# A change to a kernel

A Trainium2 kernel in raw Bass. Each change is traced through the code before it is run; then its result is given, and at the end why.

## The inputs

The reference program's inputs, by name, type and shape:

~~~text
L0_attn_X: float32 [2, 2048, 512]
L0_attn_ln_g: float32 [512]
L0_attn_ln_b: float32 [512]
L0_attn_Wq: float32 [512, 512]
L0_attn_bq: float32 [512]
L0_attn_Wk: float32 [512, 512]
L0_attn_bk: float32 [512]
L0_attn_Wv: float32 [512, 512]
L0_attn_bv: float32 [512]
L0_attn_Wo: float32 [512, 512]
L0_attn_bo: float32 [512]
L0_ffn_gate_up_packed: int32 [2816, 64]
L0_ffn_gate_up_scales: float16 [4, 2816]
L0_ffn_down_packed: int32 [512, 176]
L0_ffn_down_scales: float16 [11, 512]
~~~

## The kernel

This version passes the check below.

~~~python
import concourse.bass as bass
import concourse.mybir as mybir
F32 = mybir.dt.float32
F32R = mybir.dt.float32r
F16 = mybir.dt.float16
BF16 = mybir.dt.bfloat16
I32 = mybir.dt.int32
U16 = mybir.dt.uint16
ALU = mybir.AluOpType
ACT = mybir.ActivationFunctionType
AX = mybir.AxisListType
B, S, D, H, DH = 2, 2048, 512, 16, 32
T = B * S
I = 1408
IC = I // 128
KC = D // 128
NT = T // 512
SC = float(1.0 / (32.0 ** 0.5))
NEG = -1.0e30
BASE = 16512
C0 = 7936
WD0 = C0 + 45056
A0 = C0 + 90112
X0 = A0 + 45056
H0 = X0 + 32768
XB0 = H0 + 20480
XR0 = XB0 + 8192
QS0 = A0
KP0 = C0 + 65536
LAG = 9
class Lane:
    def __init__(self, nc, name):
        self.nc, self.name = nc, name
        self.items, self.seen = [], {}
        self.phase = 0
        self.fresh()
    def fresh(self):
        self.sem = self.nc.alloc_semaphore(f"{self.name}{self.phase}")
        self.key = f"{self.name}{self.phase}"
        self.phase += 1
        self.n = 0
    def need(self, *toks):
        for t in toks:
            if t is None:
                continue
            key, sem, value = t
            if self.seen.get(key, 0) >= value:
                continue
            self.seen[key] = value
            self.items.append(lambda e, sem=sem, value=value: e.wait_ge(sem, value))
    def do(self, fn, *toks, sig=True):
        self.need(*toks)
        if not sig:
            self.items.append(fn)
            return None
        self.n += 1
        sem = self.sem
        self.items.append(lambda e: fn(e).then_inc(sem, 1))
        return (self.key, sem, self.n)
    def last(self):
        return (self.key, self.sem, self.n) if self.n else None
    def run(self, e):
        for f in self.items:
            f(e)
class Dma:
    N = 32
    def __init__(self, nc, sp):
        self.sp = sp
        self.sems = [nc.alloc_semaphore(f"dma{i}") for i in range(self.N)]
        self.count = [0] * self.N
        self.i = 0
    def go(self, dst, src, *toks):
        k = self.i % self.N
        self.i += 1
        sem = self.sems[k]
        if self.count[k]:
            self.sp.need((f"dma{k}", sem, self.count[k]))
        self.count[k] += 16
        self.sp.need(*toks)
        self.sp.items.append(lambda e: e.dma_start(dst, src).then_inc(sem, 16))
        return (f"dma{k}", sem, self.count[k])
class Prog:
    def __init__(self, nc, a):
        self.nc, self.a = nc, a
        self.pe, self.dve, self.act = Lane(nc, "pe"), Lane(nc, "dve"), Lane(nc, "act")
        self.pool, self.sp = Lane(nc, "pool"), Lane(nc, "sp")
        self.lanes = [self.pe, self.dve, self.act, self.pool, self.sp]
        self.dma = Dma(nc, self.sp)
        self.nuid = 0
    def at(self, shape, dt, off):
        self.nuid += 1
        return self.nc.alloc_sbuf_tensor_at(f"sb{self.nuid}", list(shape), dt, offset=BASE + off)
    def meet(self, skip, pe):
        count = list(self.dma.count)
        for key, _, value in skip:
            k = int(key[3:])
            count[k] = min(count[k], value - 16)
        toks = [ln.last() for ln in self.lanes]
        toks += [(f"dma{k}", self.dma.sems[k], c) for k, c in enumerate(count) if c > 0]
        for ln in self.lanes:
            ln.need(*(toks if pe is None or ln is not self.pe else pe))
        for ln in self.lanes:
            ln.fresh()
    def mm(self, out, l, r, st, sp, *toks, sig=False):
        return self.pe.do(lambda e: e.matmul(out, l, r, start=st, stop=sp), *toks, sig=sig)
    def tr(self, out, x, ident, *toks, sig=False):
        return self.pe.do(lambda e: e.transpose(out, x, ident), *toks, sig=sig)
    def af(self, out, x, func, *toks, **kw):
        return self.act.do(lambda e: e.activation(out, x, func, **kw), *toks)
    def tt(self, ln, out, x, y, op, *toks):
        return ln.do(lambda e: e.tensor_tensor(out, x, y, op), *toks)
    def ts(self, ln, out, x, s1, s2, op0, op1, *toks):
        if op1 is None:
            return ln.do(lambda e: e.tensor_scalar(out, x, s1, None, op0), *toks)
        return ln.do(lambda e: e.tensor_scalar(out, x, s1, s2, op0, op1), *toks)
    def stt(self, out, x, s, y, op0, op1, *toks):
        return self.dve.do(lambda e: e.scalar_tensor_tensor(out, x, s, y, op0, op1), *toks)
    def cp(self, ln, out, x, *toks):
        return ln.do(lambda e: e.tensor_copy(out, x), *toks)
    def rsqrt_steps(self, out, x, scale, eps, mult, w, *toks):
        v, g, t = w[:, 0, :], w[:, 1, :], w[:, 2, :]
        d = self.dve
        k = self.ts(d, v, x, scale / mult ** 2, eps / mult ** 2, ALU.mult, ALU.add, *toks)
        yield k
        k = self.ts(d, t.bitcast(I32), v.bitcast(I32), 1, None, ALU.logical_shift_right, None, k)
        yield k
        k = self.ts(d, g.bitcast(I32), t.bitcast(I32), -1.0, float(0x5F3759DF), ALU.mult, ALU.add, k)
        yield k
        for n in range(3):
            k = self.tt(d, t, g, g, ALU.mult, k)
            yield k
            k = self.stt(t, t, -0.5, v, ALU.mult, ALU.mult, k)
            yield k
            k = self.stt(out if n == 2 else g, t, 1.5, g, ALU.add, ALU.mult, k)
            yield k
    def rsqrt(self, *args):
        return list(self.rsqrt_steps(*args))[-1]
def constants(p):
    o = 0
    def take(shape, dt, size):
        nonlocal o
        t = p.at(shape, dt, o)
        o += (size + 31) // 32 * 32
        return t
    p.idf = take([128, 128], F32, 512)
    p.idh = take([128, 128], F16, 256)
    p.idb = take([128, 128], BF16, 256)
    p.mS = take([128, 128], BF16, 256)
    p.mT = take([128, 128], BF16, 256)
    p.ones = take([128, 32], F32, 128)
    p.two14 = take([128, 4], F32, 16)
    p.st = take([128, 4, 6], F32, 96)
    p.mv = take([128, 4, 2], F32, 32)
    p.rs = take([128, 4], F32, 32)
    p.w4 = take([128, 3, 4], F32, 48)
    p.ss = take([128, 4], F32, 32)
    p.r4 = take([128, 4], F32, 32)
    p.w5 = take([128, 3, 4], F32, 48)
    p.st2 = take([128, 4, 6], F32, 96)
    p.mv2 = take([128, 4, 2], F32, 32)
    p.rs2 = take([128, 4], F32, 32)
    p.bias = take([128, 4, 4], F32, 64)
    p.bvb = take([128, 512], F32, 2048)
    p.bob = take([128, 512], F32, 2048)
    p.sg = take([128, 22, 4], F32, 352)
    p.sd = take([128, 4, 11], F32, 176)
    p.junk = take([128, 512], BF16, 1024)
    assert o <= C0
    a, pool = p.a, p.pool
    k0 = pool.do(lambda e: e.memset(p.idf[:, :], 0.0))
    k1 = pool.do(lambda e: e.memset(p.mS[:, :], 0.0))
    k2 = pool.do(lambda e: e.memset(p.mT[:, :], 0.0))
    pool.do(lambda e: e.memset(p.ones[:, :], 1.0))
    pool.do(lambda e: e.memset(p.two14[:, :], 16384.0))
    p.kid = pool.do(lambda e: e.affine_select(out=p.idf[:, :], in_=p.idf[:, :], compare_op=ALU.not_equal, fill=1.0,
                                              base=0, pattern=[[-1, 128]], channel_multiplier=1), k0)
    pool.do(lambda e: e.affine_select(out=p.mS[:, :], in_=p.mS[:, :], compare_op=ALU.is_ge, fill=NEG,
                                      base=0, pattern=[[-1, 128]], channel_multiplier=1), k1)
    pool.do(lambda e: e.affine_select(out=p.mT[:, :], in_=p.mT[:, :], compare_op=ALU.is_ge, fill=NEG,
                                      base=0, pattern=[[1, 128]], channel_multiplier=-1), k2)
    p.cp(pool, p.idh[:, :], p.idf[:, :], p.kid)
    p.cp(pool, p.idb[:, :], p.idf[:, :], p.kid)
    p.marks = p.at([32, 4, 512], F16, H0)
    p.kmarks = pool.do(lambda e: e.memset(p.marks[:, :, :], 0.0))
    for s in range(2):
        p.kmarks = pool.do(lambda e, s=s: e.affine_select(
            out=p.marks[:, :, :], in_=p.marks[:, :, :], compare_op=ALU.not_equal, fill=1.0, base=-4 * s,
            pattern=[[-1, 4], [0, 512]], channel_multiplier=1), p.kmarks)
def attention_vectors(p):
    a = p.a
    rows = p.at([16, 128], F32, XR0 + 7168)
    ks = [p.dma.go(rows[4 * n:4 * n + 4, :], a[f"L0_attn_{name}"].rearrange("(c p) -> c p", p=128))
          for n, name in enumerate(("ln_g", "ln_b", "bq", "bk"))]
    p.dma.go(p.bvb[:, :], a["L0_attn_bv"].partition_broadcast(128))
    p.dma.go(p.bob[:, :], a["L0_attn_bo"].partition_broadcast(128))
    p.kdk = [p.dma.go(p.dk.rearrange("p (j r s) -> p j r s", j=4, r=4)[:, :, r, :], p.marks[:, :, :], p.kmarks)
             for r in range(4)]
    def turn():
        k = p.tr(p.b[7][:, 0:16], rows[:, :], p.idf[0:16, 0:16], *ks, sig=True)
        k = p.cp(p.dve, p.bias[:, :, :].rearrange("p a b -> p (a b)"), p.b[7][:, 0:16], k)
        return p.ts(p.dve, p.bias[:, 2, :], p.bias[:, 2, :], SC, None, ALU.mult, None, k)
    return turn
def psum(p):
    p.bank = [p.nc.alloc_psum_tensor(f"ps{i}", [128, 512], F32) for i in range(2)]
    p.pair = [p.nc.alloc_psum_tensor(f"pp{i}", [128, 2, 512], F32) for i in range(3)]
    p.b = [p.bank[0][:, :], p.bank[1][:, :]] + [p.pair[i][:, n, :] for i in range(3) for n in range(2)]
def ffn_memory(p):
    p.wg = p.at([128, IC, KC, 2, 128], F32R, C0)
    p.wd = p.at([128, IC, 2, D], F32R, WD0)
    p.x1 = [p.at([128, KC, 512], F32R, X0 + 16384 * i) for i in range(2)]
    p.x2 = [p.at([128, KC, 512], F32R, X0 + 16384 * i + 8192) for i in range(2)]
    p.acc = [[p.at([128, 512], F32, A0 + 6144 * u + 2048 * i) for i in range(3)] for u in range(2)]
    p.tmp = [p.at([128, 512], F32, A0 + 12288 + 2048 * i) for i in range(2)]
    p.ysb = [p.at([128, 512], F32, A0 + 16384 + 2048 * i) for i in range(4)]
    p.h1 = [p.at([128, 512], F32R, H0 + 2048 * i) for i in range(3)]
    p.h2 = [p.at([128, 512], F32R, H0 + 6144 + 2048 * i) for i in range(3)]
    p.sil = [p.at([128, 512], F32, H0 + 12288 + 2048 * i) for i in range(2)]
    p.h = [p.at([128, 512], F32, H0 + 16384 + 2048 * i) for i in range(2)]
    p.xb = [p.at([128, 512], F32, XB0 + 2048 * i) for i in range(4)]
    p.xr = [p.at([128, 512], F32, XR0 + 2048 * i) for i in range(4)]
class Dequant:
    def __init__(self, p):
        self.p = p
        a, dve = p.a, p.dve
        o = X0 + 16384
        self.pk = p.at([128, IC, 192], I32, o)
        self.v = p.at([128, 4, 768], U16, o + 8448)
        self.w32 = [p.at([128, 4, 128], F32, XR0 + 2048 * i) for i in range(2)]
        self.t1 = [p.at([128, 384], U16, XR0 + 4096 + 1536 * i) for i in range(2)]
        sc16 = p.at([11, 2816 + 512], F16, A0 + 24576 + 13312)
        sc32 = p.at([11, 2816 + 512], F32, A0 + 24576)
        gu = a["L0_ffn_gate_up_packed"].rearrange("(u i p) w -> u p i w", u=2, p=128)
        ks1 = p.dma.go(sc16[0:4, 0:2816], a["L0_ffn_gate_up_scales"])
        ks2 = p.dma.go(sc16[0:11, 2816:3328], a["L0_ffn_down_scales"])
        self.kpk = [p.dma.go(self.pk[:, :, 64 * u:64 * u + 64], gu[u]) for u in range(2)]
        dn = a["L0_ffn_down_packed"].rearrange("(h p) (i w) -> h p i w", p=128, w=16)
        self.kpk += [p.dma.go(self.pk[:, :, 128 + 16 * h:144 + 16 * h], dn[h]) for h in range(4)]
        c1 = p.af(sc32[0:4, 0:2816], sc16[0:4, 0:2816], ACT.Copy, ks1)
        c2 = p.af(sc32[0:11, 2816:3328], sc16[0:11, 2816:3328], ACT.Copy, ks2, scale=16384.0)
        for t in range(22):
            k1 = p.tr(p.b[4][:, 4 * t:4 * t + 4], sc32[0:4, 128 * t:128 * t + 128], p.idf[0:4, 0:4], p.kid, c1,
                      sig=t == 21)
        for t in range(4):
            k2 = p.tr(p.b[5][:, 11 * t:11 * t + 11], sc32[0:11, 2816 + 128 * t:2944 + 128 * t], p.idf[0:11, 0:11], c2,
                      sig=t == 3)
        self.e1 = p.af(p.sg[:, :, :].rearrange("p a b -> p (a b)"), p.b[4][:, 0:88], ACT.Copy, k1)
        self.e2 = p.af(p.sd[:, :, :].rearrange("p a b -> p (a b)"), p.b[5][:, 0:44], ACT.Copy, k2)
        self.two14 = p.two14[:, :].unsqueeze(2).unsqueeze(3).broadcast_to([128, 4, 32, 4])
        self.t_free = [None, None]
        self.v_free = [None, None]
        self.w_free = [None, None]
        self.n = 0
        self.kd = {}
    def decode(self, i):
        p, dve = self.p, self.p.dve
        half = slice(384 * (i % 2), 384 * (i % 2) + 384)
        u = self.pk[:, :, :].rearrange("p a b -> p (a b)").bitcast(U16)[:, 384 * i:384 * i + 384]
        pend, done = [], None
        for m in range(5):
            if m < 4:
                t, v = self.t1[m % 2], self.v[:, m, half]
                p.ts(dve, t[:, :], u, 12 - 4 * m, 0x8000, ALU.logical_shift_left, ALU.bitwise_and, self.t_free[m % 2],
                     *self.kpk)
                yield
                sh = 9 - 4 * m
                op = ALU.logical_shift_left if sh >= 0 else ALU.logical_shift_right
                k = p.ts(dve, v, u, abs(sh), 0x0E00, op, ALU.bitwise_and, self.v_free[i % 2])
                pend.append((m, t, v, k))
                yield
            if m >= 1:
                j, t, v, k = pend.pop(0)
                done = self.t_free[j % 2] = p.tt(dve, v, v, t[:, :], ALU.bitwise_or, k)
                if m == 4:
                    self.kd[i] = (384 * (i % 2), done)
                yield
    def scaled(self, i, part):
        p = self.p
        at, k = self.kd[i]
        v = self.v[:, :, at + 128 * part:at + 128 * part + 128].bitcast(F16).rearrange("p b (g q) -> p g q b", g=4)
        s = self.two14 if part < 2 else p.sd[:, :, i].unsqueeze(2).unsqueeze(3).broadcast_to([128, 4, 32, 4])
        r = self.n % 2
        self.n += 1
        w = self.w32[r]
        k = p.tt(p.pool, w[:, :, :].rearrange("p g (q b) -> p g q b", b=4), v, s, ALU.mult, k, self.e2, p.kid,
                 self.w_free[r])
        self.v_free[i % 2] = k
        return r, k
    def turned(self, i, part, r, kw, bk, free):
        p = self.p
        for g in range(4):
            k = p.tr(bk[:, 128 * g:128 * g + 128], self.w32[r][:, g, :], p.idf[:, :], kw, free, sig=g == 3)
        self.w_free[r] = k
        if part < 2:
            return p.af(p.wg[:, i, :, part, :], bk.rearrange("p (g o) -> p g o", g=4), ACT.Copy, k)
        k = p.af(p.wd[:, i, 0, :], bk, ACT.Copy, k)
        return p.tt(p.dve, p.wd[:, i, 1, :], bk, p.wd[:, i, 0, :], ALU.subtract, k)
def weight_pieces(p):
    out = []
    for i in range(IC):
        row = [(p.wg[:, i, :, :, :].rearrange("p a b c -> p (a b c)").bitcast(F32), p.dg[i])]
        row += [(p.wd[:, i, :, :].rearrange("p a b -> p (a b)").bitcast(F32), p.dd[i])]
        out.append(row)
    return out
def ffn(p, src, dst, src_done, dst_done, dequantize=False, loaded=None, ahead=None, start=None, settle=()):
    pe, dve, act, pool = p.pe, p.dve, p.act, p.pool
    ring, Y = p.b[0:4], p.b[4:8]
    srcv = src.rearrange("(n t p) d -> n t p d", t=4, p=128)
    dstv = dst.rearrange("(n t p) d -> n t p d", t=4, p=128)
    pieces = weight_pieces(p)
    xb_free, x_free, x_ready, kx = [None] * 4, [None, None], {}, {}
    ring_free, nring = [None] * 4, [0]
    acc_free, tmp_free = [[None] * 3, [None] * 3], [None] * 2
    sil_free, h_free, hh_free, h_ready = [None] * 2, [None] * 2, [None] * 3, {}
    y_free, ysb_free, xr_free, kr = [None] * 4, [None] * 4, [None] * 4, {}
    last = {"mv": None, "r4": None, "turned": None}
    ky, later = [None] * 4, []
    def take():
        nring[0] += 1
        return (nring[0] - 1) % 4
    def load(tt):
        kx[tt] = [p.dma.go(p.xb[tb][:, :], srcv[tt, tb], xb_free[tb], src_done.get(4 * tt + tb)) for tb in range(4)]
    def stats(tt, kn):
        free, last["mv"] = last["mv"], kn
        return norm_steps(p, p.xb, kx[tt], kn, (p.st, p.mv, p.rs, p.w4), free and free[3])
    def chunk(tt, c, kn):
        r = take()
        for tb in range(4):
            k = p.tr(ring[r][:, 128 * tb:128 * tb + 128], p.xb[tb][:, 128 * c:128 * c + 128], p.idf[:, :], kn[tb],
                     ring_free[r], sig=tb == 3)
        if c == 3:
            xb_free[:] = [k] * 4
        i = tt % 2
        ka = p.af(p.x1[i][:, c, :], ring[r], ACT.Copy, k, x_free[i])
        ring_free[r] = x_ready[(tt, c)] = p.tt(dve, p.x2[i][:, c, :], ring[r], p.x1[i][:, c, :], ALU.subtract, ka)
    def scale(m):
        if m < 3 * IC:
            todo[m] = deq.scaled(*divmod(m, 3))
    def turned(m):
        i, part = divmod(m, 3)
        w, k = todo.pop(m)
        r = take()
        k = ring_free[r] = last["turned"] = deq.turned(i, part, w, k, ring[r], ring_free[r])
        (kg if part < 2 else kdn).setdefault(i, []).append(k)
        scale(m + 2)
    def group(tt, i, c, u):
        n, r = tt * IC + i, take()
        w, a = p.wg[:, i, c, u, :], p.acc[u][n % 3][:, :]
        p.mm(ring[r], w, p.x1[tt % 2][:, c, :], True, False, ring_free[r], x_ready[(tt, c)], *kg[i])
        k = p.mm(ring[r], w, p.x2[tt % 2][:, c, :], False, True, sig=True)
        if i == IC - 1 and c == KC - 1:
            x_free[tt % 2] = k
        return lambda: evacuate(n, c, u, r, a, p.sg[:, IC * u + i, c:c + 1], k)
    def evacuate(n, c, u, r, a, s, k):
        if c == 0:
            ring_free[r] = acc_k[u] = p.af(a, ring[r], ACT.Copy, k, ksg, acc_free[u][n % 3], scale=s)
        elif c == 1 and u == 1:
            t = p.tmp[n % 2][:, :]
            ring_free[r] = k = p.af(t, ring[r], ACT.Copy, k, tmp_free[n % 2], scale=s)
            acc_k[u] = tmp_free[n % 2] = p.tt(pool, a, a, t, ALU.add, k, acc_k[u])
        else:
            ring_free[r] = acc_k[u] = p.stt(a, ring[r], s, a, ALU.mult, ALU.add, k, ksg, acc_k[u])
    def gated(tt, i):
        n = tt * IC + i
        s, h = p.sil[n % 2], p.h[n % 2]
        k = acc_free[0][n % 3] = p.af(s[:, :], p.acc[0][n % 3][:, :], ACT.Silu, acc_k[0], sil_free[n % 2])
        ln = dve if deq is not None and tt == 0 else pool
        h_ready[n] = sil_free[n % 2] = acc_free[1][n % 3] = p.tt(ln, h[:, :], s[:, :], p.acc[1][n % 3][:, :], ALU.mult,
                                                                 k, acc_k[1], h_free[n % 2])
    def parts(n):
        h, h1 = p.h[n % 2], p.h1[n % 3]
        k1 = p.af(h1[:, :], h[:, :], ACT.Copy, h_ready[n], hh_free[n % 3])
        return lambda: rest(n, k1)
    def rest(n, k1):
        h, h1, h2 = p.h[n % 2], p.h1[n % 3], p.h2[n % 3]
        h_free[n % 2] = h_ready[n] = p.tt(pool, h2[:, :], h[:, :], h1[:, :], ALU.subtract, k1)
    def down(n, tb):
        tt, i = divmod(n, IC)
        h1, h2 = p.h1[n % 3], p.h2[n % 3]
        c = slice(128 * tb, 128 * tb + 128)
        end = i == IC - 1
        p.mm(Y[tb], h1[:, c], p.wd[:, i, 0, :], i == 0, False, h_ready[n], y_free[tb], *kdn[i])
        p.mm(Y[tb], h1[:, c], p.wd[:, i, 1, :], False, False)
        k = p.mm(Y[tb], h2[:, c], p.wd[:, i, 0, :], False, end, sig=end or tb == 3)
        if tb == 3:
            hh_free[n % 3] = k
        if end:
            y = p.ysb[tb][:, :]
            k = y_free[tb] = p.af(y, Y[tb], ACT.Copy, k, ysb_free[tb])
            ky[tb] = k
            if tb == 3:
                later.append(finish(tt))
    def residual(tt):
        kr[tt] = [p.dma.go(p.xr[tb][:, :], srcv[tt, tb], xr_free[tb], src_done.get(4 * tt + tb)) for tb in range(4)]
    def finish(tt):
        ks = []
        for tb in range(4):
            o, y = p.ss[:, tb:tb + 1], p.ysb[tb][:, :]
            ks.append(p.af(p.junk[:, :], y, ACT.Square, ky[tb], last["r4"], act.last(), accum_out=o))
            yield from range(1, 4)
        for k in p.rsqrt_steps(p.r4[:, :], p.ss[:, :], 1.0 / D, 1e-6, 0.5, p.w5, *ks):
            yield
        for tb in range(4):
            x = p.xr[tb][:, :]
            ko = p.stt(x, p.ysb[tb][:, :], p.r4[:, tb:tb + 1], x, ALU.mult, ALU.add, kr[tt][tb], k)
            ysb_free[tb] = last["r4"] = ko
            xr_free[tb] = dst_done[4 * tt + tb] = p.dma.go(dstv[tt, tb], x, ko)
            yield
    def tick():
        if later and next(later[0], 0) == 0:
            later.pop(0)
            tick()
    todo, acc_k = {}, [None, None]
    if start is None:
        load(0)
    deq = Dequant(p) if dequantize else None
    vectors = attention_vectors(p) if dequantize else None
    kg, kdn = loaded or ({}, {})
    ksg = deq.e1 if dequantize else None
    kn = []
    if start is None:
        for _ in stats(0, kn):
            pass
    else:
        last["mv"] = kn = start["kn"]
    if deq is not None:
        for i in range(2):
            for _ in deq.decode(i):
                pass
            if i == 0:
                scale(0)
                scale(1)
    for c in range(KC):
        chunk(0, c, kn)
    load(1)
    if deq is not None:
        for m in range(3):
            turned(m)
        y_free[3] = vectors()
        act.need(*p.kdk)
    for tt in range(NT):
        first = deq is not None and tt == 0
        delay = 2 if start is not None and tt == 0 else 0
        for i in range(IC):
            n = tt * IC + i
            turn = first and i + 1 < IC
            for c in range(KC):
                ready = [group(tt, i, c, u) for u in (1, 0)]
                if c:
                    ready.reverse()
                for f in ready:
                    f()
                    tick()
                    if tt == NT - 1 and i > 5:
                        tick()
                if c == 0 and n:
                    subtract = parts(n - 1)
                if c == 1 and n:
                    subtract()
                if 4 * n + c >= LAG:
                    down(*divmod(4 * n + c - LAG, 4))
                if turn and c < 3:
                    turned(3 * (i + 1) + c)
                if first and c == 0:
                    decoding = deq.decode(i + 3) if i + 3 < IC else iter(())
                    if i == 0:
                        for _ in deq.decode(2):
                            pass
                if first and c:
                    for _ in range(5):
                        next(decoding, None)
                if tt + 1 < NT:
                    if c == 1 and 0 <= i - delay - 4 < 4 and not first:
                        chunk(tt + 1, i - delay - 4, kn)
                    if i == IC - 1 and first:
                        x_free[1] = last["turned"]
                        chunk(tt + 1, c, kn)
            if n == 0:
                for ln in (act, dve, pool):
                    ln.need(*settle[:12])
                p.sp.need(*settle)
            gated(tt, i)
            if i == (5 if first else delay) and tt + 1 < NT:
                kn = []
                later.append(stats(tt + 1, kn))
            if i == (IC - 1 if first else 8 + delay):
                if first:
                    xr_free[:] = [last["turned"]] * 4
                residual(tt)
                if tt + 2 < NT:
                    load(tt + 2)
            if tt == NT - 1 and i == 3 and ahead is not None:
                later.append(ahead(last["mv"][3], *xb_free))
            if deq is not None and tt in (2, 3) and i >= 3:
                for s, d in pieces[i - 3 + 8 * (tt - 2)] if i - 3 + 8 * (tt - 2) < IC else ():
                    p.dma.go(d, s)
    n = NT * IC
    parts(n - 1)()
    for d in range(4 * n - LAG, 4 * n):
        down(*divmod(d, 4))
    while later:
        tick()
    return xr_free, ring_free + y_free
def norm_steps(p, xb, kx, kn, bufs, free):
    st, mv, rs, w = bufs
    dve, ks = p.dve, []
    for tb in range(4):
        o, x, m = st[:, tb, :], xb[tb][:, :], mv[:, tb, :]
        k = dve.do(lambda e, o=o, x=x: e.bn_stats(o, x), kx[tb])
        yield
        ks.append(dve.do(lambda e, o=o, m=m: e.bn_aggr(m, o), k, free))
        yield
    for k in p.rsqrt_steps(rs[:, :], mv[:, :, 1], 1.0, 1e-5, 1.0, w, *ks):
        yield
    for tb in range(4):
        kn.append(p.ts(dve, xb[tb][:, :], xb[tb][:, :], mv[:, tb, 0:1], rs[:, tb:tb + 1], ALU.subtract, ALU.mult, k))
        yield
class Qkv:
    def __init__(self, p, b, raw):
        self.p, self.b = p, b
        self.wraw = [p.at([128, KC, D], F32, o) for o in raw]
        self.srcv = p.xa[S * b:S * (b + 1), :].rearrange("(n t p) d -> n t p d", t=4, p=128)
        self.xb = p.xb
        self.bufs = [(p.st, p.mv, p.rs, p.w4), (p.st2, p.mv2, p.rs2, p.w5)]
        self.s_free, self.xb_free = [None, None], [None] * 4
        self.kx, self.kraw = {}, {}
    def load(self, tt, *toks):
        p = self.p
        self.kx[tt] = [p.dma.go(self.xb[tb][:, :], self.srcv[tt, tb], self.xb_free[tb],
                                p.xa_done[16 * self.b + 4 * tt + tb], *toks) for tb in range(4)]
    def weight(self, n, *toks):
        self.kraw[n] = self.p.dma.go(self.wraw[n][:, :, :], self.p.a["L0_attn_" + ("Wq", "Wk", "Wv")[n]].rearrange(
            "(c p) n -> p c n", p=128), *toks)
    def norm(self, tt):
        for rnd in range(2):
            kn = []
            yield from norm_steps(self.p, self.xb, self.kx[tt], kn, self.bufs[rnd], self.s_free[rnd])
            self.kx[tt], self.s_free[rnd] = kn, kn[3]
    def run(self, x1_free):
        p = self.p
        pe, dve, act, pool = p.pe, p.dve, p.act, p.pool
        o = QS0 + 32768
        wh = [p.at([128, KC, D], F32R, o + 16384 * i) for i in range(3)]
        wl = [p.at([128, KC, D], F32R, o + 16384 * i + 8192) for i in range(3)]
        xnt = [p.at([128, 512], F32, KP0 + 16384 + 2048 * i) for i in range(2)]
        q32 = [p.at([128, 512], F32, KP0 + 20480 + 2048 * i) for i in range(2)]
        xo = [KP0, o + 49152]
        xh = [p.at([128, KC, 512], F32R, xo[i]) for i in range(2)]
        xl = [p.at([128, KC, 512], F32R, xo[i] + 8192) for i in range(2)]
        tbank, t_free = [p.b[0], p.b[1]], [None, None]
        ring, ring_free, nr = p.b[2:8], [None] * 6, [0]
        xnt_free, q32_free, x_free = [None] * 2, [None] * 2, [[], list(x1_free)]
        x_ready, kw, nq = {}, {}, [0]
        kx, xb = self.kx, self.xb
        def turn(tt, c):
            i, f = tt % 2, c % 2
            for tb in range(4):
                k = p.tr(tbank[f][:, 128 * tb:128 * tb + 128], xb[tb][:, 128 * c:128 * c + 128], p.idf[:, :],
                         kx[tt][tb], t_free[f], sig=tb == 3)
            ka = t_free[f] = p.af(xnt[f][:, :], tbank[f], ACT.Identity, k, xnt_free[f], scale=p.bias[:, 0, c:c + 1],
                                  bias=p.bias[:, 1, c:c + 1])
            kh = p.cp(dve, xh[i][:, c, :], xnt[f][:, :], ka, *x_free[i])
            xnt_free[f] = x_ready[(tt, c)] = p.tt(dve, xl[i][:, c, :], xnt[f][:, :], xh[i][:, c, :], ALU.subtract, kh)
            if c == 3:
                self.xb_free = [k] * 4
        def split(n, *toks):
            ka = p.af(wh[n][:, :, :], self.wraw[n][:, :, :], ACT.Copy, self.kraw[n], *toks)
            kw[n] = p.tt(dve, wl[n][:, :, :], self.wraw[n][:, :, :], wh[n][:, :, :], ALU.subtract, ka)
        def group(tt, lh, ll, rh, rl, k, beside=None):
            r = nr[0] % 6
            nr[0] += 1
            for c in range(KC):
                p.mm(ring[r], lh(c), rh(c), c == 0, False, ring_free[r], x_ready[(tt, c)], k)
                p.mm(ring[r], lh(c), rl(c), False, False)
                k = p.mm(ring[r], ll(c), rh(c), False, c == KC - 1, sig=c == KC - 1)
                if beside is not None:
                    beside()
            return r, k
        def features(tt, f, n):
            i = tt % 2
            ts_, fs = slice(512 * tt, 512 * tt + 512), slice(128 * f, 128 * f + 128)
            dst = (p.qs, p.ks)[n]
            r, k = group(tt, lambda c: wh[n][:, c, fs], lambda c: wl[n][:, c, fs], lambda c: xh[i][:, c, :],
                         lambda c: xl[i][:, c, :], kw[n])
            s = nq[0] % 2
            nq[0] += 1
            ka = ring_free[r] = p.af(q32[s][:, :], ring[r], ACT.Identity, k, q32_free[s], scale=SC if n == 0 else 1.0,
                                     bias=p.bias[:, 2 + n, f:f + 1])
            kh = p.cp(dve, dst[:, f, 0, ts_], q32[s][:, :], ka)
            q32_free[s] = p.tt(pool, dst[:, f, 1, ts_], q32[s][:, :], dst[:, f, 0, ts_], ALU.subtract, kh)
        def values(tt, tb, beside=None):
            i = tt % 2
            c0 = slice(128 * tb, 128 * tb + 128)
            r, k = group(tt, lambda c: xh[i][:, c, c0], lambda c: xl[i][:, c, c0], lambda c: wh[2][:, c, :],
                         lambda c: wl[2][:, c, :], kw[2], beside)
            ring_free[r] = p.tt(dve, p.v[:, 4 * tt + tb, :], ring[r], p.bvb[:, :], ALU.add, k)
            if tb == 3:
                x_free[i] = [k]
        turn(0, 0)
        turn(0, 1)
        split(1)
        turn(0, 2)
        turn(0, 3)
        split(0, kw[1])
        split(2, *x1_free[:8])
        self.load(1)
        later, rest = [], []
        for tt in range(4):
            if tt < 3:
                later.append(self.norm(tt + 1))
            for g in range(8):
                if tt == 3 and g == 2:
                    att = Attention(p, self.b, [pe.last(), dve.last(), pool.last()])
                features(tt, g // 2, 1 - g % 2)
                for _ in range(7):
                    if later and next(later[0], 0) == 0:
                        later.pop(0)
            for tb in range(4):
                if tt == 3:
                    rest.append(lambda beside, tb=tb: values(3, tb, beside))
                else:
                    values(tt, tb)
                    turn(tt + 1, tb)
            if tt < 2:
                self.load(tt + 2)
        return att, rest, ring_free
class Attention:
    def __init__(self, p, b, ready):
        self.p, self.b = p, b
        o = QS0 + 32768
        self.kp = [p.at([128, 4, S], F16, KP0), p.at([128, 4, S], F16, o)]
        self.qp = [p.at([128, 4, S], F16, o + 65536 - 49152 * i) for i in range(2)]
        self.stacked, self.last_use, self.kc = {}, {}, {}
        self.restack(0, *ready)
        self.marks(0, *ready)
    def restack(self, hg, *toks):
        p, i = self.p, hg % 2
        for j in range(4):
            rows, ks = slice(32 * j, 32 * j + 32), []
            for r, (wk, wq) in enumerate(((0, 0), (1, 0), (0, 1))):
                at = slice(32 * r, 32 * r + 32)
                ks.append(p.dma.go(self.kp[i][at, j, :], p.ks[rows, hg, wk, :], self.last_use.get(hg - 2), *toks))
                ks.append(p.dma.go(self.qp[i][at, j, :], p.qs[rows, hg, wq, :], self.last_use.get(hg - 2), *toks))
            self.stacked[(hg, j)] = ks
    def marks(self, i, *toks):
        self.kc[i] = self.p.dma.go(self.kp[i][96:128, :, :].rearrange("p j s -> p (j s)"), self.p.dk, *self.p.kdk, *toks)
    def pending(self):
        return [t for ks in self.stacked.values() for t in ks] + list(self.kc.values())
    def run(self, out, before, banks):
        p = self.p
        pe, dve, act, pool = p.pe, p.dve, p.act, p.pool
        kp, qp = self.kp, self.qp
        o = QS0 + 65536
        NE = 4
        E = [p.at([128, 4, 512], F32, o + 8192 * i) for i in range(NE)]
        o = KP0 + 16384
        rec = p.at([128, 512], F32, o)
        pm = [p.at([128, 16, 4], F32, o + 2048 + 256 * i) for i in range(2)]
        nm = [p.at([128, 4, 4], F32, o + 2560 + 64 * i) for i in range(2)]
        mc = [p.at([128, 4, 32], F16, o + 2688 + 256 * i) for i in range(2)]
        mbank = [p.b[0], p.b[1]]
        st = p.b[3:6]
        AV, RS = p.b[6], p.b[7]
        avn = p.qs[:, :, :, :].rearrange("p g a s -> p g (a s)").bitcast(F32)
        mc_free = [act.do(lambda e, x=mc[i]: e.activation(x[:, :, :], p.mS[:, :].rearrange("p (a b) -> p a b", a=4),
                                                          ACT.Copy, scale=0.0)) for i in range(2)]
        m_free, nmx = [None, None], [0]
        pm_free, nm_free, ngrp = [None, None], [None, None], [0]
        biased = {}
        def take():
            nmx[0] = (nmx[0] + 1) % len(mbank)
            return nmx[0]
        def max_units():
            pend = None
            for hg in range(4):
                i = hg % 2
                for qt in range(4):
                    g = ngrp[0] % 2
                    ngrp[0] += 1
                    cnt = 0
                    for qb in range(4):
                        q0 = 512 * qt + 128 * qb
                        nk = q0 + 128
                        nj = (4, 2, 1, 1)[qb]
                        units = [(j, 1, ck) for j in range(4) for ck in range(qt)]
                        units += [(j, nj, qt) for j in range(0, 4, nj)]
                        for j0, many, ck in sorted(units):
                            k0, k1 = 512 * ck, min(512 * ck + 512, nk)
                            r, w = take(), k1 - k0
                            diag = ck == qt
                            for j in range(j0, j0 + many):
                                c0 = w * (j - j0)
                                k = p.mm(mbank[r][:, c0:c0 + w], qp[i][0:96, j, q0:q0 + 128], kp[i][0:96, j, k0:k1],
                                         True, not diag, m_free[r], *self.stacked[(hg, j)], sig=not diag)
                                if diag:
                                    k = p.mm(mbank[r][:, c0 + w - 128:c0 + w], p.idb[:, :], p.mS[:, :], False, True,
                                             sig=j == j0 + many - 1)
                            out = pm[g][:, 4 * qb + j0:4 * qb + j0 + many, ck]
                            x = mbank[r][:, 0:many * w].rearrange("p (j k) -> p j k", j=many)
                            m_free[r] = dve.do(lambda e, out=out, x=x: e.reduce_max(out, x, AX.X), k, pm_free[g])
                            cnt += 1
                            spent[0] += many * w + 64
                            if pend is not None and cnt == 4:
                                pend()
                                pend = None
                            yield 1
                    pend = combine(hg, qt, g)
            pend()
            yield 1
        def combine(hg, qt, g):
            out, x = nm[g][:, :, :].rearrange("p a b -> p (a b)"), pm[g][:, :, 0:qt + 1]
            k = dve.do(lambda e: e.reduce_max(out, x, AX.X, negate=True), dve.last(), nm_free[g])
            pm_free[g] = k
            k = p.cp(dve, mc[g][:, :, 0:4], nm[g][:, :, :], k, mc_free[g])
            kd = nm_free[g] = p.tt(dve, mc[g][:, :, 4:8], nm[g][:, :, :], mc[g][:, :, 0:4], ALU.subtract, k)
            def rows():
                r = take()
                for qb in range(4):
                    k = p.mm(mbank[r][96:128, 128 * qb:128 * qb + 128], mc[g][:, qb, :], p.idh[:, :], True, True, kd,
                             m_free[r], sig=qb == 3)
                mc_free[g] = k
                q = slice(512 * qt, 512 * qt + 512)
                i = hg % 2
                k = m_free[r] = p.af(qp[i][96:128, 0, q], mbank[r][96:128, :], ACT.Copy, k, self.last_use.get(hg - 2))
                biased[(hg, qt)] = [k] + [p.dma.go(qp[i][96:128, j, q], qp[i][96:128, 0, q], k) for j in range(1, 4)]
            return rows
        gen = max_units()
        spent, work, parts = [0], [0], []
        def advance(w):
            work[0] += w
            if parts:
                parts.pop(0)()
            while spent[0] < min(9000 + work[0] * PACE * 2, 40000 + work[0] * PACE) and next(gen, 0) != 0:
                pass
        steps = [(hg, qt, kt) for hg in range(4) for qt in range(4) for kt in range(4 * qt + 4)]
        st_free, nst = [None] * 3, [0]
        e_free, exp_ready, av_done, summed = [None] * NE, {}, {}, {}
        av_free, rs_free, rec_free = [None], [None], [None]
        copied, normed = {}, {}
        def offset(n):
            hg, qt, kt = steps[n]
            return max(0, kt - 4 * qt) * 128
        def score(n, j):
            hg, qt, kt = steps[n]
            i, off = hg % 2, offset(n)
            diag = kt >= 4 * qt
            r = nst[0] = (nst[0] + 1) % 3
            k = p.mm(st[r][:, off:512], kp[i][:, j, 128 * kt:128 * kt + 128], qp[i][:, j, 512 * qt + off:512 * qt + 512],
                     True, not diag, st_free[r], self.kc[i], *biased[(hg, qt)], sig=not diag)
            if diag:
                k = p.mm(st[r][:, off:off + 128], p.idb[:, :], p.mT[:, :], False, True, sig=True)
            st_free[r] = exp_ready[(n, j)] = p.af(E[n % NE][:, j, off:512], st[r][:, off:512], ACT.Exp, k,
                                                  e_free[n % NE])
            self.last_use[hg] = k
        def weigh(n):
            hg, qt, kt = steps[n]
            off = offset(n)
            for j in range(4):
                h = 4 * hg + j
                k = p.mm(AV[32 * j:32 * j + 32, off:512], p.v[:, kt, 32 * h:32 * h + 32], E[n % NE][:, j, off:512], kt == 0,
                         kt == 4 * qt + 3, exp_ready[(n, j)], av_free[0], sig=j == 3)
            av_done[n] = k
            if kt == 4 * qt + 3:
                q = slice(512 * qt, 512 * qt + 512)
                av_free[0] = copied[(hg, qt)] = p.af(avn[:, hg, q], AV, ACT.Copy, k)
            if n % 2:
                for h in range(2):
                    c = slice(2 * h, 2 * h + 2)
                    summed[n] = p.tt(pool, E[(n - 1) % NE][:, c, off:512], E[(n - 1) % NE][:, c, off:512],
                                     E[n % NE][:, c, off:512], ALU.add, av_done[n - 1], exp_ready[(n, 2 * h + 1)])
        def total(n):
            hg, qt, kt = steps[n]
            off = offset(n - 1)
            last = kt == 4 * qt + 3
            for j in range(4):
                k = p.mm(RS[32 * j:32 * j + 32, off:512], p.ones[:, :], E[(n - 1) % NE][:, j, off:512], kt == 1, last,
                         summed[n], rs_free[0], sig=j == 3)
            e_free[(n - 1) % NE] = e_free[n % NE] = k
            if last:
                q = slice(512 * qt, 512 * qt + 512)
                def invert(c, k=k):
                    x = slice(64 * c, 64 * c + 64)
                    rs_free[0] = k = dve.do(lambda e: e.reciprocal(rec[:, x], RS[:, x]), k, rec_free[0])
                    if c == 7:
                        rec_free[0] = normed[(hg, qt)] = p.tt(pool, avn[:, hg, q], avn[:, hg, q], rec[:, :], ALU.mult, k,
                                                              copied[(hg, qt)])
                parts.extend(lambda c=c: invert(c) for c in range(8))
        total_work = sum((512 - offset(n)) * 10 for n in range(len(steps)))
        total_max = sum(4 * (512 * qt + 128 * qb + 128) + 64 * (4 * qt + (1, 2, 4, 4)[qb])
                        for qt in range(4) for qb in range(4)) * 4
        PACE = total_max / total_work
        for f in before:
            f(lambda: next(gen))
        p.af(p.junk[:, 0:1], p.ones[:, 0:1], ACT.Exp, act.last())
        p.meet(self.pending(), banks + m_free)
        mbank.append(p.b[2])
        m_free.append(None)
        advance(0)
        self.restack(1)
        self.marks(1)
        N = len(steps)
        for n in range(N + 3):
            wide = 512 - offset(min(n, N - 1))
            before = 512 - offset(min(max(n - 1, 0), N - 1))
            if n < N:
                hg, qt, kt = steps[n]
                while (hg, qt) not in biased:
                    next(gen)
                for j in range(4):
                    score(n, j)
                    advance(wide)
            if 1 <= n <= N:
                weigh(n - 1)
                advance(4 * before)
            if n >= 3 and n % 2:
                total(n - 2)
                advance(4 * before)
            if n < N:
                if steps[n] == (2, 1, 0):
                    out.weight(*[t for j in range(4) for t in self.stacked[(3, j)]])
                if steps[n] == (2, 3, 0):
                    parts.extend(lambda c=c: out.convert(c) for c in range(KC))
                if steps[n] == (3, 2, 2):
                    parts.extend(lambda c=c, q=qt - 2: out.split(q, c, normed[(c, q)], self.last_use[2])
                                 for c in range(KC))
            if n < N and kt == 15 and hg + 2 < 4:
                self.restack(hg + 2)
        for f in parts:
            f()
        return normed, m_free + st_free + av_free + rs_free
class Out:
    def __init__(self, p, b):
        self.p, self.b = p, b
        o = QS0 + 32768
        self.wraw = p.at([128, KC, D], F32, C0 + 8192)
        self.wh, self.wl = (p.at([128, KC, D], F32R, C0 + 16384 + 8192 * i) for i in range(2))
        self.ah = [p.at([128, KC, 512], F32R, x) for x in (KP0, o)]
        self.al = [p.at([128, KC, 512], F32R, x + 8192) for x in (KP0, o)]
        self.xr = [p.at([128, 512], F32, (o + 32768 if i < 12 or b == 0 else XR0 - 24576) + 2048 * i)
                   for i in range(16)]
        self.avn = p.qs[:, :, :, :].rearrange("p g a s -> p g (a s)").bitcast(F32)
        self.kw, self.ka = {}, {}
    def weight(self, *toks):
        p = self.p
        self.kraw = p.dma.go(self.wraw[:, :, :], p.a["L0_attn_Wo"].rearrange("(c p) n -> p c n", p=128), *toks)
    def convert(self, c):
        p = self.p
        k = p.af(self.wh[:, c, :], self.wraw[:, c, :], ACT.Copy, self.kraw)
        self.kw[c] = p.tt(p.dve, self.wl[:, c, :], self.wraw[:, c, :], self.wh[:, c, :], ALU.subtract, k)
    def split(self, q, c, *toks):
        p, i = self.p, q % 2
        x = self.avn[:, c, 512 * q:512 * q + 512]
        k = p.af(self.ah[i][:, c, :], x, ACT.Copy, *toks)
        self.ka[(q, c)] = p.tt(p.dve, self.al[i][:, c, :], x, self.ah[i][:, c, :], ALU.subtract, k)
    def run(self, normed, ring_free, prefetch):
        p, b = self.p, self.b
        dve, pool = p.dve, p.pool
        xr, wh, wl, ah, al = self.xr, self.wh, self.wl, self.ah, self.al
        src = p.xa[S * b:S * (b + 1), :].rearrange("(n t p) d -> n t p d", t=4, p=128)
        dst = p.xc[S * b:S * (b + 1), :].rearrange("(n t p) d -> n t p d", t=4, p=128)
        a_free, done = [None] * 2, []
        beside = prefetch()
        kx = [p.dma.go(xr[n][:, :], src[n // 4, n % 4], p.xa_done[16 * b + n]) for n in range(16)]
        for n in range(16):
            q, tb = divmod(n, 4)
            i, r = q % 2, n % 8
            if tb == 0 and q < 3:
                for c in range(KC):
                    self.split(q + 1, c, normed[(c, q + 1)], a_free[(q + 1) % 2])
            c0 = slice(128 * tb, 128 * tb + 128)
            kb = p.tt(pool, xr[n][:, :], xr[n][:, :], p.bob[:, :], ALU.add, kx[n])
            for c in range(KC):
                p.mm(p.b[r], ah[i][:, c, c0], wh[:, c, :], c == 0, False, ring_free[r], self.ka[(q, c)], self.kw[c])
                p.mm(p.b[r], ah[i][:, c, c0], wl[:, c, :], False, False)
                k = p.mm(p.b[r], al[i][:, c, c0], wh[:, c, :], False, c == KC - 1, sig=c == KC - 1)
            a_free[i] = k
            ring_free[r] = p.tt(dve, xr[n][:, :], p.b[r], xr[n][:, :], ALU.add, k, kb)
            p.xc_done[16 * b + n] = p.dma.go(dst[q, tb], xr[n][:, :], ring_free[r])
            done.append(p.xc_done[16 * b + n])
            if n == 12:
                self.half_free = a_free[0]
            for _ in range(5 if n > 2 else 0):
                next(beside, None)
        for _ in beside:
            pass
        return ring_free, done
def program(nc, a):
    p = Prog(nc, a)
    p.xa = nc.dram_tensor("xa", [T, D], F32).ap()
    p.xc = nc.dram_tensor("xc", [T, D], F32).ap()
    p.xa_done, p.xc_done, out_done = {}, {}, {}
    p.dg = nc.dram_tensor("dg", [IC, 128, 1024], F32).ap()
    p.dd = nc.dram_tensor("dd", [IC, 128, 2 * D], F32).ap()
    p.dk = nc.dram_tensor("dk", [32, 4 * S], F16).ap()
    psum(p)
    constants(p)
    ffn_memory(p)
    p.qs = p.at([128, 4, 2, S], F16, QS0)
    p.ks = p.at([128, 4, 2, S], F16, C0)
    p.v = p.at([128, 16, D], F32, C0 + 32768)
    pieces = weight_pieces(p)
    qkv = [Qkv(p, 0, (A0 + 24576, A0 + 32768, XR0)), Qkv(p, 1, (C0 + 8192, C0, XR0))]
    def prefetched(b):
        return list(qkv[b].kraw.values()) + x_loads[b]
    x_loads = {}
    def ahead_of_qkv(b, free, *toks):
        qkv[b].s_free = [free, None]
        qkv[b].load(0, *toks)
        x_loads[b] = list(qkv[b].kx[0])
        return ahead_steps(b, *toks)
    def ahead_steps(b, *toks):
        for n in (1, 0) if b == 0 else (1, 0, 2):
            qkv[b].weight(n, *toks)
        yield from qkv[b].norm(0)
    x_out, banks = ffn(p, a["L0_attn_X"].rearrange("b s d -> (b s) d"), p.xa, {}, p.xa_done, dequantize=True,
                       ahead=lambda free, *toks: ahead_of_qkv(0, free, *toks))
    qkv[0].weight(2, *x_out)
    p.meet(prefetched(0) + x_out, banks)
    tiles, rest = {}, []
    for b in range(B):
        att, rest_of_qkv, banks = qkv[b].run(x_out if b else [])
        out = Out(p, b)
        normed, banks = att.run(out, rest_of_qkv, banks)
        p.meet([], [])
        if b == 0:
            banks, x_out = out.run(normed, banks, lambda: ahead_of_qkv(1, None))
            p.meet(prefetched(1) + x_out, banks)
        else:
            start = {}
            def ahead_of_ffn():
                start["kn"] = kn = []
                start["kx"] = [p.dma.go(p.xb[tb][:, :], p.xc[128 * tb:128 * tb + 128, :], p.xc_done[tb])
                               for tb in range(4)]
                return fetch(kn)
            def fetch(kn):
                normed_x = norm_steps(p, p.xb, start["kx"], kn, (p.st, p.mv, p.rs, p.w4), None)
                first = [x for i in (0, 1, 2, 3, 4, 8, 9, 10) for x in ((i, 0), (i, 1))
                         if x not in ((4, 0), (8, 1))]
                second = [(i, 1) for i in range(5, 9)]
                for n in range(64):
                    next(normed_x, 0)
                    if n % 3 == 0 and first:
                        x = first.pop(0)
                        tiles[x] = p.dma.go(*pieces[x[0]][x[1]])
                    yield
                for x in first:
                    tiles[x] = p.dma.go(*pieces[x[0]][x[1]])
                for x in second:
                    tiles[x] = p.dma.go(*pieces[x[0]][x[1]], out.half_free)
            banks, x_out = out.run(normed, banks, ahead_of_ffn)
            p.meet(list(tiles.values()) + x_out, banks)
            for i in range(4, 8):
                s, d = pieces[i][0]
                tiles[(i, 0)] = p.dma.go(s, d)
    kg, kd = ({i: [tiles[(i, m)]] for i in range(IC)} for m in range(2))
    ffn(p, p.xc, a["out"].rearrange("b s d -> (b s) d"), p.xc_done, out_done, loaded=(kg, kd), start=start,
        settle=x_out)
    p.meet([], None)
    with nc.Block() as block:
        @block.sync
        def _(e):
            p.sp.run(e)
        @block.tensor
        def _(e):
            p.pe.run(e)
        @block.vector
        def _(e):
            p.dve.run(e)
        @block.scalar
        def _(e):
            p.act.run(e)
        @block.gpsimd
        def _(e):
            p.pool.run(e)
_INS = ["L0_attn_X", "L0_attn_ln_g", "L0_attn_ln_b", "L0_attn_Wq", "L0_attn_bq", "L0_attn_Wk", "L0_attn_bk",
        "L0_attn_Wv", "L0_attn_bv", "L0_attn_Wo", "L0_attn_bo", "L0_ffn_gate_up_packed", "L0_ffn_gate_up_scales",
        "L0_ffn_down_packed", "L0_ffn_down_scales"]
def kernel(**inputs):
    import numpy as np
    import concourse.bacc as bacc
    from concourse.bass_utils import run_bass_kernel_spmd
    nc = bacc.Bacc("TRN2", target_bir_lowering=False, num_devices=1)
    arrays, a = {}, {}
    for name in _INS:
        x = np.ascontiguousarray(inputs[name])
        arrays[name] = x
        a[name] = nc.dram_tensor(name, x.shape, mybir.dt.from_np(x.dtype), kind="ExternalInput").ap()
    a["out"] = nc.dram_tensor("out", (B, S, D), F32, kind="ExternalOutput").ap()
    program(nc, a)
    r = run_bass_kernel_spmd(nc, [arrays], core_ids=[0])
    return r.results[0]["out"]
~~~

## The check

Each version is built for the chip and then run in the instruction-level simulator with its race detector on. The run must end, and the outputs must be finite and agree with the reference within bounds. A version can fail by a data race, a semaphore race, a deadlock, NaN or inf, wrong values, a read of memory that it has not written, or a refusal by the build. The simulator fills memory that was never written with NaN and refuses most reads of bytes that still belong to an earlier tile.

## Change 1, to the kernel above

~~~diff
--- before.py
+++ after.py
@@ -748,9 +748,11 @@
                      True, not diag, st_free[r], self.kc[i], *biased[(hg, qt)], sig=not diag)
             if diag:
                 k = p.mm(st[r][:, off:off + 128], p.idb[:, :], p.mT[:, :], False, True, sig=True)
-            st_free[r] = exp_ready[(n, j)] = p.af(E[n % NE][:, j, off:512], st[r][:, off:512], ACT.Exp, k,
-                                                  e_free[n % NE])
             self.last_use[hg] = k
+            def exp():
+                st_free[r] = exp_ready[(n, j)] = p.af(E[n % NE][:, j, off:512], st[r][:, off:512], ACT.Exp, k,
+                                                      e_free[n % NE])
+            return exp
         def weigh(n):
             hg, qt, kt = steps[n]
             off = offset(n)
@@ -805,14 +807,20 @@
                 hg, qt, kt = steps[n]
                 while (hg, qt) not in biased:
                     next(gen)
-                for j in range(4):
-                    score(n, j)
+            exps = []
+            for j in range(4):
+                if n < N:
+                    exps.append(score(n, j))
                     advance(wide)
+                if j == 1 and n >= 4 and n % 2 == 0:
+                    total(n - 3)
+                    advance(4 * (512 - offset(n - 4)))
+                if j:
+                    for f in exps:
+                        f()
+                    exps = []
             if 1 <= n <= N:
                 weigh(n - 1)
-                advance(4 * before)
-            if n >= 3 and n % 2:
-                total(n - 2)
                 advance(4 * before)
             if n < N:
                 if steps[n] == (2, 1, 0):
~~~

### Trace

1. The hunks, in order.
 - Hunk 1: `score` records `self.last_use[hg] = k` and returns a closure `exp`. The closure does the ACT Exp from `st[r]` (banks `p.b[3:6]`) to `E[n % NE]` and sets `st_free[r]` and `exp_ready[(n, j)]`.
 - Hunk 2: the loop over j collects closures. Those for j=0 and j=1 are emitted after score 1; j=2 and j=3 each emit at once. `total(n - 3)` runs at j==1 for even n>=4, replacing `total(n - 2)` at the end of odd n>=3. It touches RS (`p.b[7]`), `e_free`, `rs_free` and `parts`.

2. Closure binding. Does `exp` see a later r or k? Both are locals of one `score` call, and k takes its last value, the diagonal matmul's token, before the closure is made. n, j and off are per call too. `e_free[n % NE]` is a list lookup made when the closure runs. The names bind correctly.

3. Score banks with two exps outstanding. `r = nst[0] = (nst[0] + 1) % 3`, so score s reuses the bank of score s-3.
 - (n,0) reuses the bank of (n-1,1), and (n,1) that of (n-1,2). Both exps were emitted in trip n-1.
 - (n,2) reuses (n-1,3), also emitted.
 - (n,3) reuses (n,0), whose exp was emitted at j==1.
 So each matmul waits on a fresh `st_free[r]`; two deferred exps with three banks leave no stale token.

4. E slots, NE = 4. Which total frees the slot that trip n overwrites? Slot n%4 last held step n-4.
 - n=0..3: no earlier user.
 - n=4: scores 0 and 1, then `total(1)` sets `e_free[0]` and `e_free[1]`, then the exps of (4,0) and (4,1) read `e_free[0]`.
 - n=5: slot 1, already set by `total(1)`.
 - n=6: `total(3)` sets slots 2 and 3 before the first exp.
 - n=158: `total(155)` sets slots 154%4=2 and 155%4=3; step 158 uses slot 2.
 The deferral of j=0 is exactly what places the exp after the total for even n. The total's token covers the other readers: it waited on `summed[n]` from the Pool, and the `weigh` matmuls of both steps stand earlier on PE. The Trainium skill's TensorE page states that matmuls complete in program order. ACT is therefore ordered after every reader of the slot.

5. Does `total(n-3)` find `summed[n-3]`? `weigh(m)` sets `summed[m]` for odd m, in trip m+1 = n-2. For n=4, `weigh(1)` ran in trip 2. For n=160, `weigh(157)` ran in trip 158. The key exists two trips earlier.

6. First and last totals. There are 160 steps, so odd m runs 1..159, and trips run 0..162. Even n from 4 to 162 gives m = 1, 3, ..., 159: all 80, once each and in order. At n=160 and 162 no scores are made, but the j loop still reaches j==1; `offset(158)` is in range, and `exps` is empty. The accumulation flags `kt == 1` and `last` follow the same m, so every RS group opens and closes as before.

7. RS reuse. `total` of a last step appends eight `invert` parts, each popped by one `advance`; `rs_free[0]` is final only after the eighth. Are there eight pops before the next group's first total?
 - After the total in trip n: its own advance, j=2, j=3 and weigh, 4 pops.
 - Trip n+1: four scores and weigh, 5 pops.
 - Trip n+2: j=0 and j=1, 2 pops before the total.
 That is 11, against 1+5+5 = 11 before. Parts already queued could spoil it:
 - Converts are appended at the end of trip 104, step (2,3,0). Trip 105 makes five pops and clears all four; `total(103)`, the last of (2,2), comes in trip 106.
 - Splits are appended at the end of trip 134, step (3,2,2). `total(131)`, the last of (3,1), is now in that same trip, so its eight inverts stand first. Four pop in trip 134 and four in trip 135, before `total(133)` in trip 136.
 Thus `total(133)` waits on the eighth reciprocal, and no DVE read of bank 7 is overtaken.

8. What the splits read. `normed[(c, q)]` is looked up when the lambda runs, for q=0, c up to 3. Group (3,0) ends at step 123; `total(123)` is in trip 126, and its inverts are done by trip 128. The key is present. `last_use[2]` is complete since trip 119, because `score` still sets it directly.

9. Can the maxima generator now outrun `restack`? The limit is `40000 + work[0] * PACE`. `total_max` is 78592*4 = 314368 and `total_work` 696320, so PACE is about 0.45. By the end of hg 0 (trip 39) about 78592 + 40000 = 118592 is allowed, while hg 2 begins at 157184. At trip 79 it is about 197184 against 235776 for hg 3. The new total's advance shifts work by only a few thousand. `self.stacked` has its keys in time, and the `rows` writes for hg 2 and 3 still see a finished `last_use`.

10. Deadlock. Could ACT's exps wait for a total that waits for ACT? Exp (n,0) waits on `total(n-3)`, which waits on the Pool add of step n-3, whose exp is earlier on ACT. Generator copies that land on ACT between score 0 and its exp wait only on instructions already emitted. Every token comes from an already emitted instruction, so emission order is one consistent order and no cycle forms.

11. Legality and the tail. Operands, dtypes and shapes of every instruction are unchanged. After the loop the remaining inverts run through `for f in parts: f()`, so the returned `rs_free` is final, and `st_free` holds the last exps for `Out.run`.

12. Weighing. No fault was found. The riskiest access is the exp of an even n into `E[n % NE]`, closed by `e_free[(n - 1) % NE] = e_free[n % NE] = k` in `total(n - 3)`, emitted before the deferred exps. Next is bank 7 reuse, closed by 11 pops against 8 inverts. The forecast is a pass.

Verdict before the run: it passes the check (chance of passing: 95 in 100).

### Result

The version passed the check.

## Why change 1 passed

A near version failed with a data race:

~~~text
RaceCondition: Single-core race (core 0)
WRITE(sb120_168) without proper synchronization with prior op READ(sb120_168) which is PE instruction #3537, but this WRITE is only synchronized with PE instructions through #3535.
Prior Instruction I-6145 :  PE Matmult wait:S[pool2]>=2 out=[dt.float32@pp2_set+512:[[1024, 32], [1, 512]]] in=[dt.float32@sb120_168_set:[[2048, 128], [1, 512]], dt.float32@sb6_54_set:[[32, 128], [1, 32]]] start_tensor_calc=True stop_tensor_calc=False tile_size=(128, 32) tile_position=(0, 0) 
[cut]
~~~

From that version to this one:

~~~diff
--- before.py
+++ after.py
@@ -749,7 +749,9 @@
             if diag:
                 k = p.mm(st[r][:, off:off + 128], p.idb[:, :], p.mT[:, :], False, True, sig=True)
-            st_free[r] = exp_ready[(n, j)] = p.af(E[n % NE][:, j, off:512], st[r][:, off:512], ACT.Exp, k,
-                                                  e_free[n % NE])
             self.last_use[hg] = k
+            def exp():
+                st_free[r] = exp_ready[(n, j)] = p.af(E[n % NE][:, j, off:512], st[r][:, off:512], ACT.Exp, k,
+                                                      e_free[n % NE])
+            return exp
         def weigh(n):
             hg, qt, kt = steps[n]
@@ -806,11 +808,16 @@
                 while (hg, qt) not in biased:
                     next(gen)
+            exps = []
             for j in range(4):
                 if n < N:
-                    score(n, j)
+                    exps.append(score(n, j))
                     advance(wide)
                 if j == 1 and n >= 4 and n % 2 == 0:
                     total(n - 3)
                     advance(4 * (512 - offset(n - 4)))
+                if j:
+                    for f in exps:
+                        f()
+                    exps = []
             if 1 <= n <= N:
                 weigh(n - 1)
~~~

The weakest place is the reuse of `E[n % NE]` with `NE = 4`. For even n, slot n%4 last held step n-4, and its last reader is `total(n - 3)`, now placed at j==1. The exp of (n,0) and (n,1) must pick up the token set by `e_free[(n - 1) % NE] = e_free[n % NE] = k`, because `p.af(..., k, e_free[n % NE])` reads the list when the call is emitted.

The near version emitted the exp inside `score`, before that `total`. At n=4, `e_free[0]` was still None. The message's prior read fits `total(1)`: output at `pp2_set+512`, bank 7; `start_tensor_calc=True`; `wait:S[pool2]>=2`, the two Pool adds. The write is cut off; likely it is the exp of (4,0), synchronized only through PE #3535 while the read is #3537.

Here `score` returns `exp`, and `if j: for f in exps: f()` stands after `total(n - 3)`, so both exps wait on it. Odd n uses the slot's token from the previous trip. Three `st` banks bear two pending exps: (n,3) is the first to reuse the bank of (n,0), whose exp is emitted by then. The ordering rule comes from the message and the code; the TensorE page's in-order matmul completion lets one token cover the earlier `weigh` reads.

The trace in hindsight. The forecast was right. Step 4 decided it, by the token that the deferred exps read; step 3 closed the bank side. Step 1's "j=2 and j=3 each emit at once" is false: `advance(wide)` stands between `score` and `f()`. Step 4's "The deferral of j=0 is exactly what places the exp after the total" is false: j=1 is deferred too, as in the near version its exp was also emitted inside `score`, ahead of `total`. Step 2's "the diagonal matmul's token" holds only where `diag` is true; on the other steps k is the token of the one score matmul. The recounts hold: 160 steps, 80 totals, 11 pops, 78592 and 696320. The result settles, for the simulator, the bank 7 reuse of step 7 and the cycle question of step 10; the chip is not run.

To carry over. When a call that frees a rotating buffer is moved within a software pipeline, check that each writer of the slot is emitted after the free token is recorded, since the token is read at emission, and that the source banks can bear the deferred writers.
